# A change to a kernel

A Trainium2 kernel in raw Bass. Each change is traced through the code before it is run; then its result is given, and at the end why.

## The inputs

From the reference program:

~~~python
kernel_name = 'mk_seq_postln_d1_jaxref_r4_11ae71'
_drawn_inputs = setup_inputs
def setup_inputs(seed: int=0):
    np.random.seed(seed)
    _w = jnp.asarray
    def _L0_attn_setup():
        import jax, jax.numpy as jnp
        import numpy as np
        NUM_HEADS = 16
        ATT_WINDOW = 128
        GLOBAL_SIZE = 64
        key = jax.random.key(seed)
        ks = jax.random.split(key, 10)
        B, S, HID = (1, 512, 256)
        w = lambda k: jax.random.normal(k, (HID, HID), jnp.float32) * 0.02
        b = lambda k: jax.random.normal(k, (HID,), jnp.float32) * 0.02
        return {'x': jax.random.normal(ks[0], (B, S, HID), jnp.float32), 'wq': w(ks[1]), 'bq': b(ks[2]), 'wk': w(ks[3]), 'bk': b(ks[4]), 'wv': w(ks[5]), 'bv': b(ks[6]), 'wo': w(ks[7]), 'bo': b(ks[8])}
    _L0_attn_in = _L0_attn_setup()
    def _L0_ffn_setup():
        import jax, jax.numpy as jnp
        import numpy as np
        DIM = 256
        def _reference_tuple_inner(x, W_r, W_k, W_v, mu_r, mu_k):
            B, T, C = x.shape
            x_prev = jnp.concatenate([jnp.zeros((B, 1, C), x.dtype), x[:, :-1, :]], axis=1)
            xr = mu_r * x + (1.0 - mu_r) * x_prev
            xk = mu_k * x + (1.0 - mu_k) * x_prev
            r = jax.nn.sigmoid(jnp.einsum('btc,dc->btd', xr, W_r))
            k = jnp.einsum('btc,dc->btd', xk, W_k)
            k_act = jnp.square(jax.nn.relu(k))
            out = r * jnp.einsum('btc,dc->btd', k_act, W_v)
            new_state = x[:, -1, :]
            return (out, new_state)
        key = jax.random.key(seed)
        ks = jax.random.split(key, 6)
        B, T, C = (8, 512, DIM)
        x = jax.random.normal(ks[0], (B, T, C), dtype=jnp.float32)
        s = 1.0 / np.sqrt(C)
        W_r = jax.random.uniform(ks[1], (C, C), jnp.float32, -s, s)
        W_k = jax.random.uniform(ks[2], (C, C), jnp.float32, -s, s)
        W_v = jax.random.uniform(ks[3], (C, C), jnp.float32, -s, s)
        mu_r = jax.random.uniform(ks[4], (C,), jnp.float32)
        mu_k = jax.random.uniform(ks[5], (C,), jnp.float32)
        return {'x': x, 'W_r': W_r, 'W_k': W_k, 'W_v': W_v, 'mu_r': mu_r, 'mu_k': mu_k}
    _L0_ffn_in = _L0_ffn_setup()
    _d = {'L0_attn_x': _L0_attn_in['x'], 'L0_attn_wq': _L0_attn_in['wq'], 'L0_attn_bq': _L0_attn_in['bq'], 'L0_attn_wk': _L0_attn_in['wk'], 'L0_attn_bk': _L0_attn_in['bk'], 'L0_attn_wv': _L0_attn_in['wv'], 'L0_attn_bv': _L0_attn_in['bv'], 'L0_attn_wo': _L0_attn_in['wo'], 'L0_attn_bo': _L0_attn_in['bo'], 'L0_ffn_W_r': _L0_ffn_in['W_r'], 'L0_ffn_W_k': _L0_ffn_in['W_k'], 'L0_ffn_W_v': _L0_ffn_in['W_v'], 'L0_ffn_mu_r': _L0_ffn_in['mu_r'], 'L0_ffn_mu_k': _L0_ffn_in['mu_k']}
    _x0 = _d['L0_attn_x']
    _d['L0_attn_x'] = jax.random.normal(jax.random.fold_in(jax.random.key(seed), 1), (4, 2048, 256), dtype=_x0.dtype)
    del _x0
    return _d
def setup_inputs(seed=0):
    import zlib
    import numpy as np
    out = dict(_drawn_inputs(seed))
    spreads = {}
    factors = {'L0_attn_wq': 8.0,
     'L0_attn_bq': 8.0,
     'L0_attn_wk': 8.0,
     'L0_attn_bk': 52.837,
     'L0_attn_wv': 8.0,
     'L0_attn_bv': 8.0,
     'L0_attn_wo': 8.0,
     'L0_attn_bo': 15.236,
     'L0_ffn_W_r': 3.181,
     'L0_ffn_mu_r': 6.402}
    for name, (base, spread) in spreads.items():
        noise = np.random.default_rng([zlib.crc32(name.encode()), seed]).standard_normal(out[name].shape)
        drawn = base * np.exp(spread * noise) if base else spread * noise
        out[name] = jnp.asarray(drawn.astype(out[name].dtype))
    for name, factor in factors.items():
        out[name] = (out[name] * factor).astype(out[name].dtype)
    return out
~~~

## The kernel

This version passes the check below. Parts that the changes do not touch are left out, as marked.

~~~python
import concourse.bass as bass
from concourse import mybir
from contextlib import ExitStack
BATCH, SEQ, HID, HEADS = 4, 2048, 256, 16
HEAD = HID // HEADS
WIN = 128
GLOB = 64
GAP = SEQ // GLOB
GPW = WIN // GAP
CW = 4
CT = CW * WIN
CHUNKS = BATCH * SEQ // CT
CPB = SEQ // CT
KC = HID // 128
GH = 4
NG = HEADS // GH
VW = HEAD + 1
NV = HEADS * VW
COR = NV + HEADS
QPART = [0, 0, 0, 1, 1, 2]
KPART = [0, 1, 2, 0, 1, 0]
NPROD = len(QPART)
SROWS = NPROD * HEAD
SCALE = HEAD ** -0.5
EPS = 1e-5
class Chunk:
    def __init__(self, i, c):
        self.i, self.c = i, c
        self.p = c % 2
    def shift(self, d):
        return Chunk(self.i, self.c + d)
    def exists(self):
        return self.i is not None or 0 <= self.c < CHUNKS
    def is_first(self):
        return self.i is None and self.c == 0
    def number(self):
        return self.c if self.i is None else self.i * 2 + self.c
    def count(self, per_chunk, more):
        if self.i is None:
            return self.c * per_chunk + more
        assert self.c * per_chunk + more > 0
        return self.i * (2 * per_chunk) + (self.c * per_chunk + more)
    def half_count(self, per_chunk):
        if self.i is None:
            return (self.c // 2 + 1) * per_chunk
        return self.i * per_chunk + (self.c // 2 + 1) * per_chunk
def back(ch, w, d):
    q, r = divmod(w - d, CW)
    return ch.shift(q), r
def upto(eng, sem, value):
    if isinstance(value, int) and value <= 0:
        return
    eng.wait_ge(sem, value)
LOOP_FROM, LOOP_TIMES, LAST = 3, 5, CHUNKS + 2
def walk(eng, step):
    for c in range(LOOP_FROM):
        for w in range(CW):
            step(Chunk(None, c), w)
    with eng.Fori(0, LOOP_TIMES) as i:
        for c in range(LOOP_FROM, LOOP_FROM + 2):
            for w in range(CW):
                step(Chunk(i, c), w)
    for c in range(LOOP_FROM + 2 * LOOP_TIMES, LAST):
        for w in range(CW):
            step(Chunk(None, c), w)
def build(nc, x, xT, xgT, wq, wk, wv, wo, wr, wk2, wv2, bqk, bv, bo, mu_rk, out):
    f32, bf16 = mybir.dt.float32, mybir.dt.bfloat16
    ALU, ACT, AX = mybir.AluOpType, mybir.ActivationFunctionType, mybir.AxisListType
    x_tok = x.rearrange("(n w p) f -> n p w f", w=CW, p=WIN)
    out_tok = out.rearrange("(n w p) f -> n p w f", w=CW, p=WIN)
    xT_v = xT.rearrange("(k p) (n t) -> n p k t", p=128, t=CT)
    xT_b = xT.rearrange("(k p) (b t) -> b p k t", p=128, b=BATCH)
    parts_dram = nc.dram_tensor("parts_dram", (2, 2, KC, 3, 128, CT), bf16, kind="Internal").ap()
    cor_dram = nc.dram_tensor("cor_dram", (BATCH * GLOB, COR), f32, kind="Internal").ap()
    vsum_dram = nc.dram_tensor("vsum_dram", (CHUNKS, NV), f32, kind="Internal").ap()
# ... lines 76 to 78 left out
    with ctx:
        def sb(name, shape, dt=f32):
            return ctx.enter_context(nc.sbuf_tensor(name, shape, dt))
        def pb(name, shape):
            return ctx.enter_context(nc.psum_tensor(name, shape, f32))
        def sem(name):
            return ctx.enter_context(nc.semaphore(name))
        W = {k: sb("w_" + k, [128, KC, HID]) for k in ("q", "k", "v", "o", "r", "k2", "v2")}
        W_DRAM = dict(q=wq, k=wk, v=wv, o=wo, r=wr, k2=wk2, v2=wv2)
# ... lines 88 to 93 left out
        ident = sb("ident", [128, 128])
# ... lines 95 to 103 left out
        parts = sb("parts", [128, 2, 3, CT], bf16)
        rest = sb("rest", [128, 2, CT])
# ... lines 106 to 121 left out
        other = sb("other", [128, 2, NV])
        num = sb("num", [128, 2, HEADS, VW])
        rden = sb("rden", [128, 2, HEADS])
        att = sb("att", [128, 2, HID])
        attT = sb("attT", [128, 2, KC, WIN])
# ... lines 127 to 132 left out
        x1 = sb("x1", [128, 8, HID])
# ... lines 134 to 137 left out
        kact = sb("kact", [128, KC, CT])
# ... lines 139 to 142 left out
        mv2 = sb("mv2", [128, 2, 2])
        ve2 = sb("ve2", [128, 2, 1])
        rs2 = sb("rs2", [128, 2, 1])
        o_sb = sb("o_sb", [128, 2, HID])
# ... lines 147 to 164 left out
        S = pb("S", [128, 2, 512])
        T = pb("T", [128, 2, 512])
        V = pb("V", [128, 512])
        A = pb("A", [128, 512])
        B = pb("B", [128, 512])
        C = pb("C", [128, 512])
# ... lines 171 to 179 left out
        y_out = [sem(f"y_out{p}") for p in range(2)]
# ... lines 181 to 207 left out
        avT_mm = sem("avT_mm")
        attT_mm = sem("attT_mm")
        wo_mm = sem("wo_mm")
        x1T_mm = sem("x1T_mm")
        k2_mm = sem("k2_mm")
        r_mm = sem("r_mm")
        v2_mm = sem("v2_mm")
        part1 = sem("part1")
        mT_sb = sem("mT_sb")
        exp_done = sem("exp_done")
        av_sb = sem("av_sb")
        vwin_sb = sem("vwin_sb")
        e_done = sem("e_done")
        attT_sb = sem("attT_sb")
        x1T_sb = sem("x1T_sb")
        relu_done = sem("relu_done")
        th_done = sem("th_done")
        rest_done = sem("rest_done")
# ... lines 226 to 228 left out
        att_done = sem("att_done")
        mv1_done = sem("mv1_done")
        x1_done = sem("x1_done")
# ... lines 232 to 235 left out
        o_done = sem("o_done")
# ... lines 237 to 240 left out
        other_done = sem("other_done")
        x_bo_done = sem("x_bo_done")
        rs1_done = sem("rs1_done")
        rs2_done = sem("rs2_done")
# ... lines 245 to 248 left out
            def __init__(self, eng, semaphore):
                self.eng, self.sem, self.n = eng, semaphore, 0
            def link(self, ins):
                self.n += 1
                ins.then_inc(self.sem, 1)
            def after(self):
                self.eng.wait_ge(self.sem, self.n)
            def restart(self):
                if self.n:
                    self.after()
                    self.eng.sem_clear(self.sem)
                    self.n = 0
        N_FIRST, N_REST = 6, 6
        block = ctx.enter_context(nc.Block())
        @block.sync
        def _(sp):
# ... lines 265 to 269 left out
            def load_xT(ch):
                if not ch.exists():
                    return
                upto(sp, v_mm, ch.count(CW, -CW))
                sp.dma_start(xT_sb[:, ch.p, :, :], xT_v[bass.ds(ch.number(), 1)].rearrange("o p k t -> p (o k) t")
                             ).then_inc(xT_in[ch.p], 16)
            def load_tokens(ch):
                if not ch.exists():
                    return
                upto(sp, other_done, ch.count(CW, -CW))
                n = bass.ds(ch.number(), 1)
                sp.dma_start(cor[0:WIN:GAP, ch.p, :, :], cor_v[n].rearrange("o r w f -> r (o w) f")
                             ).then_inc(cor_in[ch.p], 16)
                sp.dma_start(vsum[:, ch.p, :], vsum_dram[n].rearrange("o f -> (o f)").partition_broadcast(128)
                             ).then_inc(cor_in[ch.p], 16)
            def load_x(ch, half):
                upto(sp, x_bo_done, ch.count(CW, -CW + 2 * (half + 1)))
                sp.dma_start(x_sb[:, 2 * half:2 * half + 2, :],
                             x_tok[bass.ds(ch.number(), 1)].rearrange("o p w f -> p (o w) f")[:, 2 * half:2 * half + 2, :]
                             ).then_inc(x_in[half], 16)
# ... lines 290 to 296 left out
            def now(value):
                return value if isinstance(value, int) else sp.snap(sp.to_reg(value))
            def restack(m, un):
                kind, g = un % 2, un // 2
                if un == 0:
                    read_at = now(m.count(CW * NG, -CW * NG))
                split_at = now(m.count(4, un + 1))
                stored_at = now(m.count(4 * 16, 16 * (un + 1)))
                if un == 0:
                    upto(sp, t_mm, read_at)
                sp.wait_ge(parts_done, split_at)
                sp.dma_start(parts_dram[m.p, kind, g].rearrange("s p t -> p s t"), parts[:, un % 2, :, :]
                             ).then_inc(parts_out, 16)
                sp.wait_ge(parts_out, stored_at)
                for pr, s in enumerate(KPART if kind else QPART):
                    sp.dma_start(stack[m.p][kind][HEAD * pr:HEAD * (pr + 1), 8 * g:8 * g + 8, :],
                                 parts_dram[m.p, kind, g, s].rearrange("(h d) t -> d h t", d=HEAD)
                                 ).then_inc(stack_in[m.p], 16)
# ... lines 315 to 328 left out
            sp.wait_ge(scratch_out, 16 * CPB)
            load_tokens(Chunk(None, 0))
            load_xT(Chunk(None, 1))
            def step(ch, w):
                nxt = ch.shift(1)
                if w == 0:
                    load_xT(ch.shift(2))
                if w % 2 == 0 and ch.exists():
                    load_x(ch, w // 2)
                if w == 2:
                    load_tokens(nxt)
                if w < 2 and nxt.exists():
                    restack(nxt, 2 * w)
                    restack(nxt, 2 * w + 1)
                f, fw = back(ch, w, 7)
                if f.exists():
                    sp.wait_ge(o_done, f.count(CW, fw + 1))
                    n = bass.ds(f.number(), 1)
                    sp.dma_start(out_tok[n].rearrange("o p w f -> p (o w) f")[:, fw, :], o_sb[:, fw % 2, :]
                                 ).then_inc(y_out[fw % 2], 16)
            walk(sp, step)
            for p in range(2):
                sp.wait_ge(y_out[p], 16 * CHUNKS * CW // 2)
        @block.tensor
        def _(pe):
            mm, tr = nc.tensor.matmul, nc.tensor.transpose
            def project(dst, lhs, rhs):
                for kc in range(KC):
                    last = mm(dst, lhs(kc), rhs(kc), start=(kc == 0), stop=(kc == KC - 1))
                return last
# ... lines 359 to 363 left out
            def unit(m, un):
                kind, g = un % 2, un // 2
                if un == 0:
                    pe.wait_ge(xT_in[m.p], m.half_count(16))
                    upto(pe, va_done, m.count(CW, 0))
                else:
                    pe.wait_ge(rest_done, m.count(4, un))
                project(A[:, :], lambda kc: W["qk"[kind]][:, kc, 128 * g:128 * g + 128],
                        lambda kc: xT_sb[:, m.p, kc, :]).then_inc(qk_mm, 1)
            def v_unit(m, w):
                project(A[:, 0:HID], lambda kc: xT_sb[:, m.p, kc, WIN * w:WIN * (w + 1)],
                        lambda kc: W["v"][:, kc, :]).then_inc(v_mm, 1)
# ... lines 376 to 413 left out
            def scores(ch, w, g):
                if w == 0 and g == 0:
                    pe.wait_ge(stack_in[ch.p], ch.half_count(16 * 4 * NPROD))
                upto(pe, smax_done, ch.count(CW * NG, NG * w + g - 1))
                q, k = stack[ch.p]
                tok = slice(WIN * w, WIN * (w + 1))
                for j in range(GH):
                    h = GH * g + j
                    last = mm(S[:, g % 2, WIN * j:WIN * (j + 1)], q[0:SROWS, h, tok], k[0:SROWS, h, tok],
                              start=True, stop=True)
                last.then_inc(s_mm, 1)
            def scores_T(ch, w, g):
                if g == 0:
                    pe.wait_ge(mT_sb, ch.count(CW, w + 1))
                upto(pe, exp_done, ch.count(CW * NG, NG * w + g - 1))
                q, k = stack[ch.p]
                tok = slice(WIN * w, WIN * (w + 1))
                for j in range(GH):
                    h = GH * g + j
                    dst = T[:, g % 2, WIN * j:WIN * (j + 1)]
                    mm(dst, k[0:SROWS, h, tok], q[0:SROWS, h, tok], start=True, stop=False)
                    last = mm(dst, sel[:, h:h + 1].broadcast_to([3 * HEADS, WIN]), mT[:, w % 2, :], start=False, stop=True)
                last.then_inc(t_mm, 1)
            def times_v(ch, w, g):
                pe.wait_ge(exp_done, ch.count(CW * NG, NG * w + g + 1))
                if g == 0:
                    upto(pe, av_sb, ch.count(CW, w))
                for j in range(GH):
                    h = GH * g + j
                    last = mm(V[32 * j:32 * (j + 1), WIN * g:WIN * (g + 1)], va_all[:, ch.p, w, VW * h:VW * h + 32],
                              pT[:, w % 2, h, :], start=True, stop=True)
                if g == NG - 1:
                    last.then_inc(pv_mm, 1)
            def step(ch, w):
                nxt, prev = ch.shift(1), ch.shift(-1)
# ... lines 449 to 452 left out
                if s:
                    scores(ch, w, 0)
                    scores(ch, w, 1)
                if l[0].exists():
                    pe.wait_ge(x1_done, l[0].count(CW, l[1] + 1))
                    for kc in range(KC):
                        last = tr(B[:, 128 * kc:128 * (kc + 1)],
                                  x1[:, 4 * l[0].p + l[1], 128 * kc:128 * (kc + 1)], ident[:, :])
                    last.then_inc(x1T_mm, 1)
                if nxt.exists():
                    if w < 2:
                        unit(nxt, 2 * w)
                    elif w == 2:
                        pe.wait_ge(rest_done, nxt.count(4, 4))
                        v_unit(nxt, 0)
                if w == 3 and prev.exists():
                    pe.wait_ge(relu_done, prev.count(KC, 1))
                    project(A[:, :], lambda kc: W["k2"][:, kc, 128:256], lambda kc: xk[:, kc, :]).then_inc(k2_mm, 1)
                if t[0].exists():
                    if f_before[0].exists():
                        pe.wait_ge(v2_used, f_before[0].count(CW, f_before[1] + 1))
                    else:
                        upto(pe, vwin_sb, t[0].count(CW, t[1]))
                    pe.wait_ge(m_parts_done, t[0].count(CW, t[1] + 1))
                    tr(C[:, 0:64].bitcast(bf16), m_parts[:, t[1] % 2, :, :].rearrange("p s h -> p (s h)"),
                       ident_h[:, :]).then_inc(mT_mm, 1)
                if o[0].exists():
                    upto(pe, x1T_sb, o[0].count(CW, o[1]))
                    pe.wait_ge(av_sb, o[0].count(CW, o[1] + 1))
                    for g in range(NG):
                        last = tr(B[:, 128 * g:128 * (g + 1)], av[:, o[1] % 2, WIN * g:WIN * (g + 1)], ident[:, :])
                    last.then_inc(avT_mm, 1)
                if s:
                    scores(ch, w, 2)
                    scores(ch, w, 3)
                if t[0].exists():
                    scores_T(*t, 0)
                    scores_T(*t, 1)
# ... lines 491 to 504 left out
                if o[0].exists():
                    pe.wait_ge(att_done, o[0].count(CW, o[1] + 1))
                    for kc in range(KC):
                        last = tr(B[:, 128 * kc:128 * (kc + 1)], att[:, o[1] % 2, 128 * kc:128 * (kc + 1)],
                                  ident[:, :])
                    last.then_inc(attT_mm, 1)
                if t[0].exists():
                    scores_T(*t, 2)
                    times_v(*t, 0)
                if o[0].exists():
                    pe.wait_ge(attT_sb, o[0].count(CW, o[1] + 1))
                    project(B[:, 0:HID], lambda kc: attT[:, o[1] % 2, kc, :], lambda kc: W["o"][:, kc, :]
                            ).then_inc(wo_mm, 1)
                if t[0].exists():
                    scores_T(*t, 3)
                    times_v(*t, 1)
                if f[0].exists():
                    if t[0].exists():
                        pe.wait_ge(vwin_sb, t[0].count(CW, t[1] + 1))
                    else:
                        pe.wait_ge(v2_used, f_before[0].count(CW, f_before[1] + 1))
                    pe.wait_ge(mix_done, f[0].count(2, 2))
                    project(C[:, 0:HID], lambda kc: xr[:, kc, WIN * f[1]:WIN * (f[1] + 1)],
                            lambda kc: W["r"][:, kc, :]).then_inc(r_mm, 1)
                if t[0].exists():
                    times_v(*t, 2)
                    times_v(*t, 3)
                if nxt.exists() and w == 3:
                    pe.wait_ge(va_done, nxt.count(CW, 3))
                    v_unit(nxt, 3)
                if w == 2 and prev.exists():
                    if nxt.exists():
                        pe.wait_ge(va_done, nxt.count(CW, 2))
                    else:
                        pe.wait_ge(relu_done, prev.count(KC, 0))
                    pe.wait_ge(mix_done, prev.count(2, 1))
                    project(A[:, :], lambda kc: W["k2"][:, kc, 0:128], lambda kc: xk[:, kc, :]).then_inc(k2_mm, 1)
# ... lines 542 to 550 left out
        def _(act):
# ... lines 552 to 554 left out
            for n in range(4):
                kind, g = n // 2, n % 2
                act.wait_ge(g_proj, n + 1)
                fn((gk if kind else gq)[:, g, :], banks[n][:, 0:HID], ACT.Identity,
                   bias=b_col[:, kind, g:g + 1]).then_inc(g_qk, 1)
            def first_part(m, un):
                kind, g = un % 2, un // 2
                act.wait_ge(qk_mm, m.count(4, un + 1))
                upto(act, parts_out, m.count(64, 16 * (un - 1)))
                fn(parts[:, un % 2, 0, :], A[:, :], ACT.Identity, bias=b_col[:, kind, g:g + 1]).then_inc(part1, 1)
            for un in range(4):
                first_part(Chunk(None, 0), un)
            def sum_x(b):
                for kc in range(KC):
                    act.wait_ge(sum_loaded[kc], 16 * (b + 1))
                    fn(sum_in[kc], sum_in[kc], ACT.Identity,
                       accum_out=xsum[:, kc, b:b + 1]).then_inc(x_summed, 1)
            for b in range(BATCH):
                act.wait_ge(g_arg, b + 1)
                fn(gs2[b % 2], gs2[b % 2], ACT.Exp, scale=SCALE)
                fn(gs1[b % 2], gs1[b % 2], ACT.Exp, scale=SCALE).then_inc(g_exp, 1)
                sum_x(b)
                act.wait_ge(g_tr, b + 1)
                fn(gcT[b % 2], T[0:GLOB, :, :].rearrange("p a t -> p (a t)"), ACT.Copy).then_inc(g_cT, 1)
            def step(ch, w):
                nxt, prev = ch.shift(1), ch.shift(-1)
                s, t = ch.exists(), back(ch, w, 1)
                o, l = back(ch, w, 2), back(ch, w, 3)
                f = back(ch, w, 7)
                if l[0].exists():
                    act.wait_ge(x1T_mm, l[0].count(CW, l[1] + 1))
                    if l[1] == 0:
                        upto(act, mix_done, l[0].count(2, -2))
                    fn(x1T[:, l[0].p, :, 1 + WIN * l[1]:1 + WIN * (l[1] + 1)],
                       B[:, 0:HID].rearrange("p (k t) -> p k t", k=KC), ACT.Copy).then_inc(x1T_sb, 1)
                if nxt.exists() and w < 2:
                    first_part(nxt, 2 * w)
                if w == 3 and prev.exists():
                    act.wait_ge(k2_mm, prev.count(KC, 2))
                    fn(kact[:, 1, :], A[:, :], ACT.Relu).then_inc(relu_done, 1)
                if t[0].exists():
                    act.wait_ge(mT_mm, t[0].count(CW, t[1] + 1))
                    fn(mT[:, t[1] % 2, :], C[0:3 * HEADS, 0:64].bitcast(bf16), ACT.Copy).then_inc(mT_sb, 1)
                def exps(g):
                    act.wait_ge(t_mm, t[0].count(CW * NG, NG * t[1] + g + 1))
                    if g == 0:
                        upto(act, pv_mm, t[0].count(CW, t[1] - 1))
                    fn(pT[:, t[1] % 2, GH * g:GH * (g + 1), :], T[:, g % 2, :].rearrange("p (h q) -> p h q", h=GH),
                       ACT.Exp, scale=SCALE).then_inc(exp_done, 1)
                if t[0].exists():
                    exps(0)
                    exps(1)
                    act.wait_ge(vwin_mm, t[0].count(CW, t[1] + 1))
                    upto(act, other_done, t[0].count(CW, t[1] - 1))
                    fn(vwin[:, t[1] % 2, :], C[:, 0:NV], ACT.Copy).then_inc(vwin_sb, 1)
                if nxt.exists() and w < 2:
                    first_part(nxt, 2 * w + 1)
                if o[0].exists():
                    act.wait_ge(attT_mm, o[0].count(CW, o[1] + 1))
                    fn(attT[:, o[1] % 2, :, :], B[:, 0:HID].rearrange("p (k t) -> p k t", k=KC), ACT.Copy
                       ).then_inc(attT_sb, 1)
                if t[0].exists():
                    exps(2)
                    exps(3)
                if f[0].exists():
                    act.wait_ge(r_mm, f[0].count(CW, f[1] + 1))
                    upto(act, v2_used, f[0].count(CW, f[1] - 1))
                    fn(th[:, f[1] % 2, :], C[:, 0:HID], ACT.Tanh, scale=0.5).then_inc(th_done, 1)
                if t[0].exists():
                    act.wait_ge(pv_mm, t[0].count(CW, t[1] + 1))
                    upto(act, avT_mm, t[0].count(CW, t[1] - 1))
                    fn(av[:, t[1] % 2, :], V[:, :], ACT.Copy).then_inc(av_sb, 1)
                if s:
                    act.wait_ge(m_diff_done, ch.count(CW, w + 1))
                    upto(act, other_done, ch.count(CW, w - 1))
                    fn(e_zero[:, w % 2, :], negm[:, w % 2, :], ACT.Exp, scale=SCALE)
                    fn(e_cor[:, w % 2, :], m_diff[:, w % 2, :], ACT.Exp, scale=SCALE).then_inc(e_done, 1)
                if w == 2 and prev.exists():
                    act.wait_ge(k2_mm, prev.count(KC, 1))
                    upto(act, v2_mm, prev.count(CW, 0))
                    fn(kact[:, 0, :], A[:, :], ACT.Relu).then_inc(relu_done, 1)
            walk(act, step)
        @block.vector
        def _(dve):
# ... lines 639 to 653 left out
            def rest_of(m, un):
                kind, g = un % 2, un // 2
                dve.wait_ge(part1, m.count(4, un + 1))
                upto(dve, parts_done, m.count(4, un - 1))
                v.scalar_tensor_tensor(rest[:, un % 2, :], A[:, :], b_col[:, kind, g:g + 1], parts[:, un % 2, 0, :],
                                       ALU.add, ALU.subtract).then_inc(rest_done, 1)
            def v_out(m, w):
                dve.wait_ge(v_mm, m.count(CW, w + 1))
                upto(dve, pv_mm, m.count(CW, -2 * CW + w + 1))
                upto(dve, vwin_mm, m.count(CW, -2 * CW + w + 1))
                v.tensor_tensor(va[:, m.p, w, :, 0:HEAD], A[:, 0:HID].rearrange("p (h d) -> p h d", h=HEADS),
                                bv_row[:, :].rearrange("p (h d) -> p h d", h=HEADS), ALU.add).then_inc(va_done, 1)
# ... lines 666 to 669 left out
            for b in range(BATCH):
# ... lines 671 to 692 left out
                dve.wait_ge(g_exp, b + 1)
                v.tensor_tensor(gc[p], gs2[p], gs1[p], ALU.subtract).then_inc(g_cor, 1)
                dve.wait_ge(g_num, b + 1)
                v.tensor_copy(g_out[:, p, 0:NV], B[0:GLOB, 0:NV]).then_inc(g_row, 1)
            dve.wait_ge(vs_proj, 1)
            v.scalar_tensor_tensor(vs_sb[:, :].rearrange("p (h d) -> p h d", h=HEADS)[:, :, 0:HEAD],
                                   bv_row[0:BATCH, :].rearrange("p (h d) -> p h d", h=HEADS), float(SEQ),
                                   V[0:BATCH, 0:HID].rearrange("p (h d) -> p h d", h=HEADS),
                                   ALU.mult, ALU.add).then_inc(vs_done, 1)
            dve.wait_ge(w_in, 16 * N_REST)
            v.tensor_scalar(one_mu[:, :, :], mu[:, :, :], -1.0, 1.0, ALU.mult, ALU.add).then_inc(one_mu_done, 1)
            def step(ch, w):
                if w == 0:
                    chain.restart()
                nxt, prev = ch.shift(1), ch.shift(-1)
# ... lines 708 to 710 left out
                wp, op, fp = w % 2, o[1] % 2, f[1] % 2
                def maximum(g):
                    dve.wait_ge(s_mm, ch.count(CW * NG, NG * w + g + 1))
                    v.tensor_reduce(smax[:, wp, GH * g:GH * (g + 1)],
                                    S[:, g % 2, :].rearrange("p (h k) -> p h k", h=GH), AX.X, ALU.max,
                                    negate=True).then_inc(smax_done, 1)
                if w == 3 and prev.exists():
                    upto(dve, r_mm, prev.count(CW, 0))
                    for kc in range(KC):
                        dve.wait_ge(mix_a_done, prev.count(2 * KC, KC + kc + 1))
                        last = v.scalar_tensor_tensor(xr[:, kc, :], x1T[:, prev.p, kc, 1:CT + 1],
                                                      mu[:, 0, kc:kc + 1], mix_a[:, kc, :], ALU.mult, ALU.add)
                    last.then_inc(mix_done, 1)
                if s:
                    maximum(0)
                    maximum(1)
                if nxt.exists():
                    if w < 2:
                        rest_of(nxt, 2 * w)
                    elif w == 2:
                        v_out(nxt, 0)
                if o[0].exists():
                    dve.wait_ge(avT_mm, o[0].count(CW, o[1] + 1))
                    dve.wait_ge(other_done, o[0].count(CW, o[1] + 1))
                    chain.link(v.tensor_tensor(num[:, op, :, :],
# ... lines 736 to 740 left out
                    v.tensor_tensor(att[:, op, :].rearrange("p (h d) -> p h d", h=HEADS), num[:, op, :, 0:HEAD],
                                    rden[:, op, :].unsqueeze(2).broadcast_to([128, HEADS, HEAD]), ALU.mult
                                    ).then_inc(att_done, 1)
                if s:
                    maximum(2)
                    maximum(3)
                    if w == 0:
                        dve.wait_ge(cor_in[ch.p], ch.half_count(32))
                    dve.wait_ge(smax_done, ch.count(CW * NG, NG * (w + 1)))
                    upto(dve, e_done, ch.count(CW, w - 1))
                    upto(dve, m_parts_done, ch.count(CW, w - 1))
                    v.tensor_tensor(negm[:, wp, :], smax[:, wp, :], cor[:, ch.p, w, NV:COR], ALU.min
                                    ).then_inc(negm_done, 1)
                if nxt.exists():
                    if w < 2:
                        rest_of(nxt, 2 * w + 1)
# ... lines 757 to 760 left out
                if o[0].exists():
                    dve.wait_ge(wo_mm, o[0].count(CW, o[1] + 1))
                    dve.wait_ge(x_bo_done, o[0].count(CW, o[1] + 1))
                    chain.link(v.tensor_tensor(y[:, op, :], B[:, 0:HID], x_bo[:, op, :], ALU.add))
# ... lines 765 to 788 left out
                if f[0].exists():
# ... lines 790 to 796 left out
                    chain.link(v.bn_stats(st2[:, fp, :], z[:, fp, :]))
                    chain.after()
                    v.bn_aggr(mv2[:, fp, :], st2[:, fp, :]).then_inc(mv2_done, 1)
                    dve.wait_ge(rs2_done, f[0].count(CW, f[1] + 1))
                    if f[0].i is not None or f[0].c * CW + f[1] >= 2:
                        dve.wait_ge(y_out[fp], f[0].count(32, 16 * (f[1] // 2)))
                    v.tensor_scalar(o_sb[:, fp, :], z[:, fp, :], mv2[:, fp, 0:1], rs2[:, fp, :],
                                    ALU.subtract, ALU.mult).then_inc(o_done, 1)
            walk(dve, step)
        @block.gpsimd
        def _(pool):
            g_ = nc.gpsimd
            chain = Chain(pool, pool_seq)
# ... lines 810 to 831 left out
            g_.memset(eps[:, :], EPS)
            g_.memset(ones[:, :], 1.0).then_inc(const_done, 1)
            pool.wait_ge(const_done, 2)
            def split(m, un):
                chain.link(g_.tensor_copy(parts[:, un % 2, 1, :], rest[:, un % 2, :]))
                chain.after()
                g_.tensor_tensor(parts[:, un % 2, 2, :], rest[:, un % 2, :], parts[:, un % 2, 1, :], ALU.subtract
                                 ).then_inc(parts_done, 1)
            for un in range(4):
                pool.wait_ge(rest_done, un + 1)
                split(Chunk(None, 0), un)
            pool.wait_ge(w_in, 16 * N_REST)
            pool.wait_ge(one_mu_done, 1)
            def rstd(ve, rs, mv, done):
                chain.link(g_.tensor_tensor(ve, mv, eps[:, :], ALU.add))
                chain.after()
                g_.tensor_tensor(rs, ve, minus_half[:, :], ALU.pow).then_inc(done, 1)
            def step(ch, w):
                if w == 0:
# ... lines 851 to 853 left out
                o, l = back(ch, w, 2), back(ch, w, 3)
                f = back(ch, w, 7)
                wp, tp, op, fp = w % 2, t[1] % 2, o[1] % 2, f[1] % 2
                if nxt.exists() and w < 2:
                    pool.wait_ge(rest_done, nxt.count(4, 2 * w + 1))
                if w == 3 and prev.exists():
                    pool.wait_ge(relu_done, prev.count(KC, 2))
                    g_.tensor_tensor(kact[:, 1, :], kact[:, 1, :], kact[:, 1, :], ALU.mult
                                     ).then_inc(kact_done, 1)
                if o[0].exists():
                    if o[1] % 2 == 0:
                        pool.wait_ge(x_in[o[1] // 2], o[0].count(16, 16))
                    upto(pool, mv1_done, o[0].count(CW, o[1] - 1))
                    g_.tensor_tensor(x_bo[:, op, :], x_sb[:, o[1], :], bo_row[:, :], ALU.add
# ... lines 868 to 870 left out
                if s:
# ... lines 872 to 882 left out
                    g_.tensor_tensor(m_parts[:, wp, 2, :], m_rest[:, wp, :], m_parts[:, wp, 1, :], ALU.subtract
                                     ).then_inc(m_parts_done, 1)
                if t[0].exists():
                    pool.wait_ge(vwin_sb, t[0].count(CW, t[1] + 1))
                    pool.wait_ge(e_done, t[0].count(CW, t[1] + 1))
                    if nxt.exists() and w < 2:
                        pool.wait_ge(rest_done, nxt.count(4, 2 * w + 2))
                    if t[1] == 0:
                        pool.wait_ge(cor_in[t[0].p], t[0].half_count(32))
                    h3 = "p (h d) -> p h d"
                    ez = e_zero[:, tp, :].unsqueeze(2).broadcast_to([128, HEADS, VW])
# ... lines 894 to 903 left out
                    upto(pool, att_done, t[0].count(CW, t[1] - 1))
                    g_.tensor_tensor(other[:, tp, :], t_rest[:, :], t_cor[:, :], ALU.add).then_inc(other_done, 1)
                elif nxt.exists() and w < 2:
                    pool.wait_ge(rest_done, nxt.count(4, 2 * w + 2))
                    split(nxt, 2 * w + 1)
                if o[0].exists():
                    pool.wait_ge(mv1_done, o[0].count(CW, o[1] + 1))
                    rstd(ve1[:, op, :], rs1[:, op, :], mv1[:, op, 1:2], rs1_done)
                if w == 2 and prev.exists():
                    pool.wait_ge(halo_done, prev.count(1, 1))
                    for which in (1, 0):
                        for kc in range(KC):
                            if which == 0:
                                pool.wait_ge(mix_done, prev.count(2, 1))
                            g_.tensor_tensor(mix_a[:, kc, :], x1T[:, prev.p, kc, 0:CT],
                                             one_mu[:, which, kc:kc + 1].broadcast_to([128, CT]), ALU.mult
# ... lines 920 to 927 left out
def kernel(L0_attn_x, L0_attn_wq, L0_attn_bq, L0_attn_wk, L0_attn_bk, L0_attn_wv, L0_attn_bv, L0_attn_wo, L0_attn_bo,
# ... lines 929 to 944 left out
    aps = {k: nc.dram_tensor(k, a.shape, mb.dt.from_np(a.dtype), kind="ExternalInput").ap() for k, a in arrays.items()}
    out = nc.dram_tensor("out", (BATCH * SEQ, HID), mb.dt.float32, kind="ExternalOutput").ap()
# ... lines 947 to 950 left out
~~~

## The check

Each version is built for the chip and then run in the instruction-level simulator with its race detector on. The run must end, and the outputs must be finite and agree with the reference within bounds. A version can fail by a data race, a semaphore race, a deadlock, NaN or inf, wrong values, a read of memory that it has not written, or a refusal by the build. The simulator fills memory that was never written with NaN and refuses most reads of bytes that still belong to an earlier tile.

## Change 1, to the kernel above

~~~diff
--- before.py
+++ after.py
@@ -213,6 +213,7 @@
         r_mm = sem("r_mm")
         v2_mm = sem("v2_mm")
         part1 = sem("part1")
+        part2 = sem("part2")
         mT_sb = sem("mT_sb")
         exp_done = sem("exp_done")
         av_sb = sem("av_sb")
@@ -329,6 +330,12 @@
             sp.wait_ge(scratch_out, 16 * CPB)
             load_tokens(Chunk(None, 0))
             load_xT(Chunk(None, 1))
+            def store(f, fw):
+                if f.exists():
+                    sp.wait_ge(o_done, f.count(CW, fw + 1))
+                    n = bass.ds(f.number(), 1)
+                    sp.dma_start(out_tok[n].rearrange("o p w f -> p (o w) f")[:, fw, :], o_sb[:, fw % 2, :]
+                                 ).then_inc(y_out[fw % 2], 16)
             def step(ch, w):
                 nxt = ch.shift(1)
                 if w == 0:
@@ -340,12 +347,7 @@
                 if w < 2 and nxt.exists():
                     restack(nxt, 2 * w)
                     restack(nxt, 2 * w + 1)
-                f, fw = back(ch, w, 7)
-                if f.exists():
-                    sp.wait_ge(o_done, f.count(CW, fw + 1))
-                    n = bass.ds(f.number(), 1)
-                    sp.dma_start(out_tok[n].rearrange("o p w f -> p (o w) f")[:, fw, :], o_sb[:, fw % 2, :]
-                                 ).then_inc(y_out[fw % 2], 16)
+                store(*back(ch, w, 8))
             walk(sp, step)
             for p in range(2):
                 sp.wait_ge(y_out[p], 16 * CHUNKS * CW // 2)
@@ -453,12 +455,6 @@
                 if s:
                     scores(ch, w, 0)
                     scores(ch, w, 1)
-                if l[0].exists():
-                    pe.wait_ge(x1_done, l[0].count(CW, l[1] + 1))
-                    for kc in range(KC):
-                        last = tr(B[:, 128 * kc:128 * (kc + 1)],
-                                  x1[:, 4 * l[0].p + l[1], 128 * kc:128 * (kc + 1)], ident[:, :])
-                    last.then_inc(x1T_mm, 1)
                 if nxt.exists():
                     if w < 2:
                         unit(nxt, 2 * w)
@@ -468,6 +464,12 @@
                 if w == 3 and prev.exists():
                     pe.wait_ge(relu_done, prev.count(KC, 1))
                     project(A[:, :], lambda kc: W["k2"][:, kc, 128:256], lambda kc: xk[:, kc, :]).then_inc(k2_mm, 1)
+                if l[0].exists():
+                    pe.wait_ge(x1_done, l[0].count(CW, l[1] + 1))
+                    for kc in range(KC):
+                        last = tr(B[:, 128 * kc:128 * (kc + 1)],
+                                  x1[:, 4 * l[0].p + l[1], 128 * kc:128 * (kc + 1)], ident[:, :])
+                    last.then_inc(x1T_mm, 1)
                 if t[0].exists():
                     if f_before[0].exists():
                         pe.wait_ge(v2_used, f_before[0].count(CW, f_before[1] + 1))
@@ -476,15 +478,15 @@
                     pe.wait_ge(m_parts_done, t[0].count(CW, t[1] + 1))
                     tr(C[:, 0:64].bitcast(bf16), m_parts[:, t[1] % 2, :, :].rearrange("p s h -> p (s h)"),
                        ident_h[:, :]).then_inc(mT_mm, 1)
+                if s:
+                    scores(ch, w, 2)
+                    scores(ch, w, 3)
                 if o[0].exists():
                     upto(pe, x1T_sb, o[0].count(CW, o[1]))
                     pe.wait_ge(av_sb, o[0].count(CW, o[1] + 1))
                     for g in range(NG):
                         last = tr(B[:, 128 * g:128 * (g + 1)], av[:, o[1] % 2, WIN * g:WIN * (g + 1)], ident[:, :])
                     last.then_inc(avT_mm, 1)
-                if s:
-                    scores(ch, w, 2)
-                    scores(ch, w, 3)
                 if t[0].exists():
                     scores_T(*t, 0)
                     scores_T(*t, 1)
@@ -510,14 +512,7 @@
                     last.then_inc(attT_mm, 1)
                 if t[0].exists():
                     scores_T(*t, 2)
-                    times_v(*t, 0)
-                if o[0].exists():
-                    pe.wait_ge(attT_sb, o[0].count(CW, o[1] + 1))
-                    project(B[:, 0:HID], lambda kc: attT[:, o[1] % 2, kc, :], lambda kc: W["o"][:, kc, :]
-                            ).then_inc(wo_mm, 1)
-                if t[0].exists():
                     scores_T(*t, 3)
-                    times_v(*t, 1)
                 if f[0].exists():
                     if t[0].exists():
                         pe.wait_ge(vwin_sb, t[0].count(CW, t[1] + 1))
@@ -526,6 +521,13 @@
                     pe.wait_ge(mix_done, f[0].count(2, 2))
                     project(C[:, 0:HID], lambda kc: xr[:, kc, WIN * f[1]:WIN * (f[1] + 1)],
                             lambda kc: W["r"][:, kc, :]).then_inc(r_mm, 1)
+                if t[0].exists():
+                    times_v(*t, 0)
+                    times_v(*t, 1)
+                if o[0].exists():
+                    pe.wait_ge(attT_sb, o[0].count(CW, o[1] + 1))
+                    project(B[:, 0:HID], lambda kc: attT[:, o[1] % 2, kc, :], lambda kc: W["o"][:, kc, :]
+                            ).then_inc(wo_mm, 1)
                 if t[0].exists():
                     times_v(*t, 2)
                     times_v(*t, 3)
@@ -562,8 +564,12 @@
                 act.wait_ge(qk_mm, m.count(4, un + 1))
                 upto(act, parts_out, m.count(64, 16 * (un - 1)))
                 fn(parts[:, un % 2, 0, :], A[:, :], ACT.Identity, bias=b_col[:, kind, g:g + 1]).then_inc(part1, 1)
+            def second_part(m, un):
+                act.wait_ge(rest_done, m.count(4, un + 1))
+                fn(parts[:, un % 2, 1, :], rest[:, un % 2, :], ACT.Identity).then_inc(part2, 1)
             for un in range(4):
                 first_part(Chunk(None, 0), un)
+                second_part(Chunk(None, 0), un)
             def sum_x(b):
                 for kc in range(KC):
                     act.wait_ge(sum_loaded[kc], 16 * (b + 1))
@@ -581,17 +587,17 @@
                 s, t = ch.exists(), back(ch, w, 1)
                 o, l = back(ch, w, 2), back(ch, w, 3)
                 f = back(ch, w, 7)
+                if nxt.exists() and w < 2:
+                    first_part(nxt, 2 * w)
+                if w == 3 and prev.exists():
+                    act.wait_ge(k2_mm, prev.count(KC, 2))
+                    fn(kact[:, 1, :], A[:, :], ACT.Relu).then_inc(relu_done, 1)
                 if l[0].exists():
                     act.wait_ge(x1T_mm, l[0].count(CW, l[1] + 1))
                     if l[1] == 0:
                         upto(act, mix_done, l[0].count(2, -2))
                     fn(x1T[:, l[0].p, :, 1 + WIN * l[1]:1 + WIN * (l[1] + 1)],
                        B[:, 0:HID].rearrange("p (k t) -> p k t", k=KC), ACT.Copy).then_inc(x1T_sb, 1)
-                if nxt.exists() and w < 2:
-                    first_part(nxt, 2 * w)
-                if w == 3 and prev.exists():
-                    act.wait_ge(k2_mm, prev.count(KC, 2))
-                    fn(kact[:, 1, :], A[:, :], ACT.Relu).then_inc(relu_done, 1)
                 if t[0].exists():
                     act.wait_ge(mT_mm, t[0].count(CW, t[1] + 1))
                     fn(mT[:, t[1] % 2, :], C[0:3 * HEADS, 0:64].bitcast(bf16), ACT.Copy).then_inc(mT_sb, 1)
@@ -608,6 +614,7 @@
                     upto(act, other_done, t[0].count(CW, t[1] - 1))
                     fn(vwin[:, t[1] % 2, :], C[:, 0:NV], ACT.Copy).then_inc(vwin_sb, 1)
                 if nxt.exists() and w < 2:
+                    second_part(nxt, 2 * w)
                     first_part(nxt, 2 * w + 1)
                 if o[0].exists():
                     act.wait_ge(attT_mm, o[0].count(CW, o[1] + 1))
@@ -616,6 +623,8 @@
                 if t[0].exists():
                     exps(2)
                     exps(3)
+                if nxt.exists() and w < 2:
+                    second_part(nxt, 2 * w + 1)
                 if f[0].exists():
                     act.wait_ge(r_mm, f[0].count(CW, f[1] + 1))
                     upto(act, v2_used, f[0].count(CW, f[1] - 1))
@@ -701,6 +710,15 @@
                                    ALU.mult, ALU.add).then_inc(vs_done, 1)
             dve.wait_ge(w_in, 16 * N_REST)
             v.tensor_scalar(one_mu[:, :, :], mu[:, :, :], -1.0, 1.0, ALU.mult, ALU.add).then_inc(one_mu_done, 1)
+            def normalise(ch, w):
+                if not ch.exists():
+                    return
+                p = w % 2
+                dve.wait_ge(rs2_done, ch.count(CW, w + 1))
+                if ch.i is not None or ch.c * CW + w >= 2:
+                    dve.wait_ge(y_out[p], ch.count(32, 16 * (w // 2)))
+                v.tensor_scalar(o_sb[:, p, :], z[:, p, :], mv2[:, p, 0:1], rs2[:, p, :],
+                                ALU.subtract, ALU.mult).then_inc(o_done, 1)
             def step(ch, w):
                 if w == 0:
                     chain.restart()
@@ -724,23 +742,12 @@
                 if s:
                     maximum(0)
                     maximum(1)
+                normalise(*back(ch, w, 8))
                 if nxt.exists():
                     if w < 2:
                         rest_of(nxt, 2 * w)
                     elif w == 2:
                         v_out(nxt, 0)
-                if o[0].exists():
-                    dve.wait_ge(avT_mm, o[0].count(CW, o[1] + 1))
-                    dve.wait_ge(other_done, o[0].count(CW, o[1] + 1))
-                    chain.link(v.tensor_tensor(num[:, op, :, :],
-                                               B[:, :].rearrange("p (h d) -> p h d", h=HEADS)[:, :, 0:VW],
-                                               other[:, op, :].rearrange("p (h d) -> p h d", h=HEADS), ALU.add))
-                    chain.after()
-                    chain.link(v.reciprocal(rden[:, op, :], num[:, op, :, HEAD]))
-                    chain.after()
-                    v.tensor_tensor(att[:, op, :].rearrange("p (h d) -> p h d", h=HEADS), num[:, op, :, 0:HEAD],
-                                    rden[:, op, :].unsqueeze(2).broadcast_to([128, HEADS, HEAD]), ALU.mult
-                                    ).then_inc(att_done, 1)
                 if s:
                     maximum(2)
                     maximum(3)
@@ -751,6 +758,18 @@
                     upto(dve, m_parts_done, ch.count(CW, w - 1))
                     v.tensor_tensor(negm[:, wp, :], smax[:, wp, :], cor[:, ch.p, w, NV:COR], ALU.min
                                     ).then_inc(negm_done, 1)
+                if o[0].exists():
+                    dve.wait_ge(avT_mm, o[0].count(CW, o[1] + 1))
+                    dve.wait_ge(other_done, o[0].count(CW, o[1] + 1))
+                    chain.link(v.tensor_tensor(num[:, op, :, :],
+                                               B[:, :].rearrange("p (h d) -> p h d", h=HEADS)[:, :, 0:VW],
+                                               other[:, op, :].rearrange("p (h d) -> p h d", h=HEADS), ALU.add))
+                    chain.after()
+                    chain.link(v.reciprocal(rden[:, op, :], num[:, op, :, HEAD]))
+                    chain.after()
+                    v.tensor_tensor(att[:, op, :].rearrange("p (h d) -> p h d", h=HEADS), num[:, op, :, 0:HEAD],
+                                    rden[:, op, :].unsqueeze(2).broadcast_to([128, HEADS, HEAD]), ALU.mult
+                                    ).then_inc(att_done, 1)
                 if nxt.exists():
                     if w < 2:
                         rest_of(nxt, 2 * w + 1)
@@ -797,11 +816,6 @@
                     chain.link(v.bn_stats(st2[:, fp, :], z[:, fp, :]))
                     chain.after()
                     v.bn_aggr(mv2[:, fp, :], st2[:, fp, :]).then_inc(mv2_done, 1)
-                    dve.wait_ge(rs2_done, f[0].count(CW, f[1] + 1))
-                    if f[0].i is not None or f[0].c * CW + f[1] >= 2:
-                        dve.wait_ge(y_out[fp], f[0].count(32, 16 * (f[1] // 2)))
-                    v.tensor_scalar(o_sb[:, fp, :], z[:, fp, :], mv2[:, fp, 0:1], rs2[:, fp, :],
-                                    ALU.subtract, ALU.mult).then_inc(o_done, 1)
             walk(dve, step)
         @block.gpsimd
         def _(pool):
@@ -833,12 +847,10 @@
             g_.memset(ones[:, :], 1.0).then_inc(const_done, 1)
             pool.wait_ge(const_done, 2)
             def split(m, un):
-                chain.link(g_.tensor_copy(parts[:, un % 2, 1, :], rest[:, un % 2, :]))
-                chain.after()
+                pool.wait_ge(part2, m.count(4, un + 1))
                 g_.tensor_tensor(parts[:, un % 2, 2, :], rest[:, un % 2, :], parts[:, un % 2, 1, :], ALU.subtract
                                  ).then_inc(parts_done, 1)
             for un in range(4):
-                pool.wait_ge(rest_done, un + 1)
                 split(Chunk(None, 0), un)
             pool.wait_ge(w_in, 16 * N_REST)
             pool.wait_ge(one_mu_done, 1)
@@ -854,8 +866,6 @@
                 o, l = back(ch, w, 2), back(ch, w, 3)
                 f = back(ch, w, 7)
                 wp, tp, op, fp = w % 2, t[1] % 2, o[1] % 2, f[1] % 2
-                if nxt.exists() and w < 2:
-                    pool.wait_ge(rest_done, nxt.count(4, 2 * w + 1))
                 if w == 3 and prev.exists():
                     pool.wait_ge(relu_done, prev.count(KC, 2))
                     g_.tensor_tensor(kact[:, 1, :], kact[:, 1, :], kact[:, 1, :], ALU.mult
@@ -885,8 +895,6 @@
                 if t[0].exists():
                     pool.wait_ge(vwin_sb, t[0].count(CW, t[1] + 1))
                     pool.wait_ge(e_done, t[0].count(CW, t[1] + 1))
-                    if nxt.exists() and w < 2:
-                        pool.wait_ge(rest_done, nxt.count(4, 2 * w + 2))
                     if t[1] == 0:
                         pool.wait_ge(cor_in[t[0].p], t[0].half_count(32))
                     h3 = "p (h d) -> p h d"
@@ -904,7 +912,6 @@
                     upto(pool, att_done, t[0].count(CW, t[1] - 1))
                     g_.tensor_tensor(other[:, tp, :], t_rest[:, :], t_cor[:, :], ALU.add).then_inc(other_done, 1)
                 elif nxt.exists() and w < 2:
-                    pool.wait_ge(rest_done, nxt.count(4, 2 * w + 2))
                     split(nxt, 2 * w + 1)
                 if o[0].exists():
                     pool.wait_ge(mv1_done, o[0].count(CW, o[1] + 1))
~~~

### Trace

1. Hunks in order.
 - New semaphore `part2`.
 - SP: the store becomes `store(*back(ch, w, 8))`, using `o_done`, `o_sb`, `y_out`.
 - PE: the x1T transpose (bank B) moves behind `unit`/k2; `scores` 2 and 3 (bank S) move ahead of the avT transpose (B); `scores_T` 3 (T) and the r product (C) come before `times_v` 0 and 1 (V), and the wo product (B) after them.
 - ACT: `second_part` writes `parts[:, un % 2, 1, :]` from `rest`; the x1T copy moves behind `first_part`/relu.
 - DVE: `normalise` is one step later, after maxima 0 and 1; the attention block moves behind `negm`.
 - Pool: `split` loses its copy and chain link and waits on `part2`; the separate `rest_done` waits go.

2. Does a lag of 8 still reach every window? `walk` visits c = 0..17. `back(ch, w, 8)` gives (c-2, w), so (2,0) handles window 0 and (17,3) handles (15,3), the last. In the loop c is 3 and 4, giving 1 and 2; `count` asserts a positive value and 1*4+1 is positive. SP's final wait of 16*16*4/2 = 512 per parity is met.

3. Is `o_sb` safe? `normalise` waits `y_out[p]` for `ch.count(32, 16 * (w // 2))`. For (0,2) that is 16, the store of (0,0); for (1,0) it is 32, both even stores of chunk 0; for loop i=2, c=1, w=3 it is 2*64+32+16 = 176, that is 11 stores, and chunk 5 window 3 has 5*2+1 = 11 odd predecessors. At most one store per parity is in flight, so partial DMA increments cannot mix.

4. Are `z`, `mv2` and `rs2` still held at the later read? At step n `normalise` reads window n-8. The printed f section of step n uses slot `fp` of window n-7, the other parity. Slot p is refilled in step n+1 for window n-6, behind `normalise` in the DVE queue and behind the `chain.after()` waits of step n's f section, whose links are issued after `normalise`. The wait on `rs2_done` covers the Pool result, whose input is `mv2`; `z` was already waited for by `chain.after()` before `bn_aggr`. Pool's next write to `rs2[p]` needs the `mv2` of window n-6, issued later on DVE. The Pool line for `rs2` is left out; only its signal count is visible.

5. Can `normalise` deadlock? It needs `rs2_done(n-8)`, which the old code obtained inside step n-1 before DVE reached step n, so Pool needs nothing of DVE step n. It also needs store n-10, SP step n-2, which needs `normalise` of DVE step n-2. No cycle.

6. Who writes `parts[...,1,:]` and in what order? `second_part` waits `rest_done` un+1, writes, increments `part2`; `split` waits `part2` un+1, reads `rest` and `parts` slot 1, increments `parts_done`. The slot was freed by `first_part` of the same unit, earlier on ACT, through `parts_out`. For un=2 of chunk m, 64m+16 is the store of unit 0. `rest` is rewritten only after `parts_done` un-1: for un=2 that is 4m+1, unit 0 split, which follows `part2`, so ACT's read is covered too. Pool's dropped `rest_done` waits are implied by `part2`. An Identity ACTIVATE from fp32 SBUF to bf16 SBUF is legal, and the residual subtracts whatever was rounded.

7. Prologue: ACT runs first(0), second(0), first(1), and so on. PE `unit` 1 waits `rest_done` 1, from DVE after `part1` 1. first(2) waits `parts_out` 16, from the restack of unit 0, needing `parts_done` 1, needing second(0), already issued on ACT. The DVE and SP prologue calls are partly left out, but nothing in ACT's inserted waits looks forward.

8. Steady step, w=0: is there a cycle through `second_part`? ACT first(0) needs `qk_mm`, from `unit`, which PE now issues before the x1T transpose. That agrees with ACT's new order. DVE: maxima 0 and 1, normalise, `rest_of` 0. PE `scores` 2 and 3 need maxima 0 and 1 only. ACT then does x1T, mT, exps 0 and 1, vwin, second(0). These need the previous step's `m_parts_done` and x1 and an earlier step's other, so Pool waiting in `split(nxt, 0)` does not block them. `negm` needs `e_done` and `m_parts_done` only through window n-2. The attention block needs `avT_mm` and `other_done(n-2)`, from Pool's step n-1. So Pool may wait for `part2` of unit 1 before `other` of step n. Exact split placements are left out, but either printed neighbourhood is fed without Pool's later work.

9. w=1: first(2) needs unit 0's store and first(3) unit 1's. SP's step w=0 restacks 0 and 1 also need `t_mm` of PE step w=0, now issued earlier. SP then stores n-8, from early DVE. No loop forms.

10. Bank B: x1T transpose, ACT copy, `x1T_sb` waited by avT; DVE num, `att_done` waited by attT; ACT copy, `attT_sb` waited by wo; DVE y, then `x1_done` waited by the next x1T transpose. Each handover keeps its wait after the moves.

11. Banks T, V, C. `scores_T` 3 waits `exp_done` through g=1, the last reader of T slot 1. `times_v` 0 still waits `av_sb`, and each g waits its exp. The r product waits `vwin_sb` before overwriting C and `mix_done`, issued at DVE's top of w=3. ACT's exps 2 and 3 precede its Tanh, and PE's `scores_T` 3 precedes r, so no wait is inverted. ACT needs `pv_mm` only after Tanh, which needs only r. wo waits `attT_sb`, which ACT issues before exps 2. Bank A keeps its user order.

12. Chains: DVE's links per chunk are only reordered. Chunk 2 and loop chunk 4 both have o, f and nxt for every w, so the `restart` wait value fits first entry and back edge alike. Pool loses the same number of links in both. `part2` has one incrementing engine and no clear.

13. Tail: at c=16 and 17 t is absent; r waits `v2_used`, and wo is independent of it. Window (15,3) finishes f at (17,2) and is normalised and stored at (17,3).

14. Weighing: no fault was found. The riskiest new access is ACT's write of `parts[:, un % 2, 1, :]`, closed by `pool.wait_ge(part2, m.count(4, un + 1))` after and the `parts_out` wait before. The remaining doubt is the left-out Pool, DVE and PE lines around split and vwin. The forecast is a pass.

Verdict before the run: it passes the check (chance of passing: 86 in 100).

### Result

The version passed the check.

## Why change 1 passed

A near version failed with a data race:

~~~text
RaceCondition: Single-core race (core 0)
WRITE(o_sb) without proper synchronization with prior op READ(o_sb) that updates y_out1 to 512, but this WRITE only waited on y_out1 >= 496. The prior op is SDMA packets on HWDGE queue of SP (qSPDynamicHW) engines 0,1,2,3,4,5,6,7,8,9,10,11,12,13,14,15 (#619 on engine 0).
Prior Instruction I-708 :  SP DMACopy wait:S[o_done]>=64 out=[dt.float32@out_set+2064384:[[256, 128], [1, 256]]] in=[dt.float32@o_sb_set+256:[[512, 128], [1, 256]]] queue=qSPDynamicHW mode=Copy oob_is_err=True cce_op=AluOpType.bypass single_packet=False ant_dge_precooked=True  update:S[y_out1]+=16
[cut]
~~~

From that version to this one:

~~~diff
--- before.py
+++ after.py
@@ -350,5 +350,4 @@
                 store(*back(ch, w, 8))
             walk(sp, step)
-            store(Chunk(None, CHUNKS - 1), CW - 1)
             for p in range(2):
                 sp.wait_ge(y_out[p], 16 * CHUNKS * CW // 2)
@@ -819,5 +818,4 @@
                     v.bn_aggr(mv2[:, fp, :], st2[:, fp, :]).then_inc(mv2_done, 1)
             walk(dve, step)
-            normalise(Chunk(None, CHUNKS - 1), CW - 1)
         @block.gpsimd
         def _(pool):
~~~

The easiest place to break is the end of the delayed store. Change 1 moves both the write of `o_sb` and its store to `back(ch, w, 8)`, so the last window, (15,3), must still be reached, and only once. `walk` ends at step (17,3), index 71. Since 71 - 8 = 63, that step is exactly (15,3), in both `normalise(*back(ch, w, 8))` and `store(*back(ch, w, 8))`. No further `normalise` or `store` call has to follow `walk`.

The near version added `normalise(Chunk(None, CHUNKS - 1), CW - 1)` and the matching `store` after `walk`, so (15,3) was done twice. The guard `dve.wait_ge(y_out[p], ch.count(32, 16 * (w // 2)))` gives 15*32 + 16 = 496, which covers the 31 earlier odd stores. The first store of (15,3) raises `y_out1` to 512. The second `normalise` wrote `o_sb` after waiting only for 496, while that store (I-708, waiting on `o_done>=64`, that is 15*4 + 4) could still be reading. This is the pair the message names.

The rule comes from code and message: a rewrite of an `o_sb` slot must wait for the store that reads it. With one visit per window, that guard counts every earlier store of its parity. The simulator pass settles nothing about the chip.

The trace in hindsight. The forecast was right. Step 2 decided the end of the walk, "(17,3) handles (15,3)", and step 3 recounted the guard correctly: 176 is 11 stores. Together they close the risk that the near run exposed, though the trace ranked ACT's write of `parts` as riskier.

Step 13 is false in "at c=16 and 17 t is absent": `back(ch, w, 1)` at (16,0) gives (15,3), so t exists there and is absent only from (16,1). At (16,0) r therefore waits `vwin_sb`, not `v2_used`.

Step 11 is too narrow in "ACT needs `pv_mm` only after Tanh, which needs only r": `exps(0)` also waits `pv_mm`, through `t[1] - 1`, and Tanh also waits `v2_used`, through `f[1] - 1`. Both are counts of earlier windows, so the step's conclusion stands.

Steps 4, 7 and 8 lean on left-out Pool, DVE, SP and PE lines. The pass settles those doubts for the simulator only.

To carry over. When a pipelined stage is moved to a larger lag, compute which window the last loop step reaches before adding an epilogue: a repeated window passes its buffer guard, because that guard counts only the stores before the first visit.
